# A change to a kernel

A Trainium2 kernel in raw Bass. Each change is traced through the code before it is run; then its result is given, and at the end why.

## The inputs

From the reference program:

~~~python
kernel_name = 'mk_dlrm_tower_d1_rec_r8_a2a0cf'
~~~

The reference program's inputs, by name, type and shape:

~~~text
dense_ctx: float32 [2048, 16]
ids: int32 [2048, 32]
tbl_0: float32 [12500, 16]
tbl_1: float32 [1250, 16]
tbl_2: float32 [125000, 16]
tbl_3: float32 [1000, 16]
tbl_4: float32 [1000, 16]
tbl_5: float32 [1250, 16]
tbl_6: float32 [125000, 16]
tbl_7: float32 [1250, 16]
tbl_8: float32 [12500, 16]
tbl_9: float32 [1000, 16]
tbl_10: float32 [125000, 16]
tbl_11: float32 [1250, 16]
tbl_12: float32 [125000, 16]
tbl_13: float32 [125000, 16]
tbl_14: float32 [1000, 16]
tbl_15: float32 [1250, 16]
tbl_16: float32 [125000, 16]
tbl_17: float32 [1250, 16]
tbl_18: float32 [125000, 16]
tbl_19: float32 [125000, 16]
tbl_20: float32 [125000, 16]
tbl_21: float32 [1000, 16]
tbl_22: float32 [125000, 16]
tbl_23: float32 [1250, 16]
tbl_24: float32 [125000, 16]
tbl_25: float32 [12500, 16]
tbl_26: float32 [1250, 16]
tbl_27: float32 [1000, 16]
tbl_28: float32 [1000, 16]
tbl_29: float32 [1000, 16]
tbl_30: float32 [1000, 16]
tbl_31: float32 [1250, 16]
W_top1: float32 [208, 512]
b_top1: float32 [512]
W_top2: float32 [512, 256]
b_top2: float32 [256]
W_top3: float32 [256, 1]
L0_rec_W0: float32 [32, 32, 64]
L0_rec_W1: float32 [32, 64, 64]
L0_rec_W2: float32 [32, 64, 64]
~~~

## The kernel

This version passes the check below.

~~~python
from contextlib import ExitStack
import concourse.bass as bass
from concourse import mybir
F32 = mybir.dt.float32
BF16 = mybir.dt.bfloat16
I32 = mybir.dt.int32
ALU = mybir.AluOpType
ACT = mybir.ActivationFunctionType
AX = mybir.AxisListType
P = 128
B, M, D, H = 2048, 32, 16, 64
G = B // P
N = 512
DC = N // P
CHUNKS = D // DC
PAIRS = CHUNKS // 2
MQ = M // 4
HH = H // 32
KT = MQ * HH
ZU = 4
BLOCKS = KT // ZU
ZS = 2 * BLOCKS
T0 = 4
XS = 4
LG = 2 * PAIRS
BY_POOL = {(s, BLOCKS - 1, 1) for s in range(3)}
ZPG = LG * ZS - len(BY_POOL)
UPG = LG * BLOCKS
XPG = LG * 2 * HH
ROWS = 2 * M
SQ = M // 2
PARTS = 3
STACK = [(0, 0), (1, 0), (2, 0), (0, 1), (1, 1), (0, 2)]
F1, F2 = 512, 256
DMA = 16
ACC0, ACC1, ACC2 = (0, 1), (2, 0), (1, 2)
def build(nc, dense_t, ids, tables, w0_a, w0_b, w0_squares, w1, w2, wt1, bt1, wt2, bt2, wt3, out):
    x0_dram = nc.dram_tensor("x0_scratch", [ROWS, CHUNKS, N], F32, kind="Internal").ap()
    sq_dram = nc.dram_tensor("squares_scratch", [PARTS, SQ, CHUNKS, N], BF16, kind="Internal").ap()
    ctx = ExitStack()
    with ctx:
        def sb(name, shape, dt=F32):
            return ctx.enter_context(nc.sbuf_tensor(name, shape, dt))
        def sem(name):
            return ctx.enter_context(nc.semaphore(name))
        ident = sb("ident", [P, P])
        idx = sb("idx", [P, M], I32)
        looked_up = sb("looked_up", [P, M * D])
        x0_t = sb("x0_t", [P, N])
        sq_rest = sb("sq_rest", [SQ * CHUNKS, N])
        sq_parts = sb("sq_parts", [SQ * CHUNKS, PARTS, N], BF16)
        x0_b = sb("x0_b", [P, PAIRS, MQ, 2, N])
        xk_pool = sb("xk_pool", [P, N])
        l0_rep = sb("l0_rep", [P, 2, N])
        l0_z = sb("l0_z", [P, PAIRS, T0, 2, N])
        l0_sq = sb("l0_sq", [len(STACK) * SQ, PAIRS, 2, N], BF16)
        z = sb("z", [P, ZS, ZU, N])
        w0_s = sb("w0_s", [P, T0, H])
        w0_t = z[:, 0, 0, 0:T0 * H].rearrange("p (t k) -> p t k", t=T0)
        w_sq = sb("w_sq", [len(STACK) * SQ, H], BF16)
        w_sq_rest = sb("w_sq_rest", [len(STACK) * SQ, H])
        w_sq_parts = sb("w_sq_parts", [len(STACK) * SQ, PARTS, H], BF16)
        w_cin = sb("w_cin", [P, 2, KT, H])
        wt1_s = sb("wt1_s", [P, 2, F1])
        wt2_s = sb("wt2_s", [P, F1 // P, F2])
        wt3_s = sb("wt3_s", [P, F2 // P])
        bt1_s = sb("bt1_s", [P, F1 // P])
        bt2_s = sb("bt2_s", [P, F2 // P])
        zsum = sb("zsum", [P, DC * P])
        zvec = sb("zvec", [P, 3, P])
        zcross = sb("zcross", [P, 2, P])
        mlp_in = sb("mlp_in", [P, 2, P])
        mlp_zvec = [(0, 0, 0), (1, 64, 0), (2, 0, 1)]
        dense_s = mlp_in[H:H + D, 1]
        h1 = sb("h1", [P, F1 // P, P])
        h2 = sb("h2", [P, F2 // P, P])
        y_s = sb("y_s", [1, P])
        acc = ctx.enter_context(nc.psum_tensor("acc", [P, 3, N], F32))
        xk = ctx.enter_context(nc.psum_tensor("xk", [P, XS, N], F32))
        stage = ctx.enter_context(nc.psum_tensor("stage", [P, N], F32))
        weights_loaded = sem("weights_loaded")
        ident_zero = sem("ident_zero")
        ident_ready = sem("ident_ready")
        w0_ready = sem("w0_ready")
        idx_loaded = sem("idx_loaded")
        rows_looked_up = sem("rows_looked_up")
        x0_transposed = sem("x0_transposed")
        x0_in_sbuf = sem("x0_in_sbuf")
        x0_stored = sem("x0_stored")
        sq_first = sem("sq_first")
        sq_second = sem("sq_second")
        sq_left = sem("sq_left")
        sq_third = sem("sq_third")
        sq_stored = sem("sq_stored")
        sq_loaded = [sem(f"sq_loaded{p}") for p in range(PAIRS)]
        w_sq_steps = sem("w_sq_steps")
        w_sq_loaded = sem("w_sq_loaded")
        z0_loaded = [sem(f"z0_loaded{p}") for p in range(PAIRS)]
        rep_loaded = sem("rep_loaded")
        x0b_loaded = [sem(f"x0b_loaded{p}") for p in range(PAIRS)]
        l0_products = sem("l0_products")
        l0_done = sem("l0_done")
        xk_ready = sem("xk_ready")
        xk_pool_ready = sem("xk_pool_ready")
        z_by_pool = sem("z_by_pool")
        z_ready = sem("z_ready")
        z_used = sem("z_used")
        acc0_taken = sem("acc0_taken")
        acc1_taken = sem("acc1_taken")
        zvec_ready = sem("zvec_ready")
        zcross_ready = sem("zcross_ready")
        mlp_in_ready = sem("mlp_in_ready")
        dense_loaded = sem("dense_loaded")
        h1_done = sem("h1_done")
        h1_ready = sem("h1_ready")
        h2_done = sem("h2_done")
        h2_ready = sem("h2_ready")
        y_done = sem("y_done")
        y_ready = sem("y_ready")
        out_stored = sem("out_stored")
        steps_of_sync = sem("steps_of_sync")
        steps_of_pool = sem("steps_of_pool")
        weight_loads = [
            (w0_s, w0_a), (w0_t, w0_b), (w_sq_rest, w0_squares), (w_cin[:, 0], w1), (w_cin[:, 1], w2), (wt1_s[:, 0], wt1[0:P]),
            (wt2_s, wt2), (wt3_s, wt3), (bt1_s, bt1), (bt2_s, bt2),
        ]
        WEIGHTS = DMA * (len(weight_loads) + 1)
        Z0_LOADS = 6
        REP_LOADS = 4
        X0B_LOADS = 4
        def made(s, j, c):
            at = (s, j, c)
            return sum(b <= at and b not in BY_POOL for b in
                       [(i, k, e) for i in range(LG) for k in range(BLOCKS) for e in range(2)])
        def by_pool(s):
            return sum(b[0] <= s for b in BY_POOL)
        block = ctx.enter_context(nc.Block())
        @block.sync
        def _(sp):
            def load_idx(g):
                sp.dma_start(idx[:], ids[bass.ds(g, 1)].rearrange("g r m -> (g r) m")).then_inc(idx_loaded, DMA)
            def store_x0():
                for first in (0, M):
                    dst = x0_dram[first:first + M].rearrange("m c n -> (m c) n")
                    sp.dma_start(dst, x0_t[:]).then_inc(x0_stored, DMA)
            def store_squares():
                sp.dma_start(sq_dram.rearrange("p m c n -> (m c) p n"), sq_parts[:]).then_inc(sq_stored, DMA)
            def load_squares():
                for p in range(PAIRS):
                    for w in range(PARTS):
                        first, count = STACK.index((0, w)), PARTS - w
                        src = sq_dram[0:count, :, 2 * p:2 * p + 2].rearrange("p m c n -> (p m) c n")
                        dst = l0_sq[SQ * first:SQ * (first + count), p]
                        sp.dma_start(dst, src).then_inc(sq_loaded[p], DMA)
            def load_z0(pair):
                rows = x0_dram[:, 2 * pair:2 * pair + 2]
                row = CHUNKS * N
                for j in range(4):
                    shifted = rows[j + 1:j + 1 + M]
                    tiles = T0 if j < 3 else T0 - 1
                    src = bass.AP(shifted.tensor, shifted.offset, [[row, M], [4 * row, tiles], [1, 2 * N]])
                    dst = l0_z[32 * j:32 * j + 32, pair, 0:tiles].rearrange("p t c n -> p t (c n)")
                    sp.dma_start(dst, src).then_inc(z0_loaded[pair], DMA)
                for first in (96, 96 + SQ):
                    sp.dma_start(l0_z[first:first + SQ, pair, T0 - 1], rows[SQ:M]).then_inc(z0_loaded[pair], DMA)
            def load_rep(pair):
                for j in range(4):
                    sp.dma_start(l0_rep[32 * j:32 * j + 32], x0_dram[0:M, 2 * pair:2 * pair + 2]).then_inc(rep_loaded, DMA)
            def load_x0b(pair):
                for j in range(4):
                    first = x0_dram[j:j + 1, 2 * pair:2 * pair + 2]
                    src = bass.AP(first.tensor, first.offset, [[0, 32], [4 * CHUNKS * N, MQ], [1, 2 * N]])
                    dst = x0_b[32 * j:32 * j + 32, pair].rearrange("p m c n -> p m (c n)")
                    sp.dma_start(dst, src).then_inc(x0b_loaded[pair], DMA)
            def load_dense(g):
                sp.dma_start(dense_s, dense_t[bass.ds(g, 1)].rearrange("g d r -> (g d) r")).then_inc(dense_loaded, DMA)
            def iteration(g, front, lookup, mlp):
                def wait(semaphore, value):
                    sp.wait_ge(semaphore, value)
                    sp.sem_inc(steps_of_sync, 1)
                def dense():
                    if mlp:
                        wait(h1_done, g)
                    load_dense(g)
                if not front:
                    dense()
                    return
                wait(rep_loaded, 2 * REP_LOADS * DMA * (g + 1))
                for p in range(PAIRS):
                    wait(z0_loaded[p], Z0_LOADS * DMA * (g + 1))
                    wait(x0b_loaded[p], X0B_LOADS * DMA * (g + 1))
                wait(x0_in_sbuf, g + 2)
                store_x0()
                wait(x0_stored, 2 * DMA * (g + 2))
                wait(l0_done, 2 * g + 1)
                load_rep(0)
                load_z0(0)
                wait(l0_done, 2 * g + 2)
                load_z0(1)
                wait(sq_third, g + 2)
                for p in range(PAIRS):
                    wait(sq_loaded[p], PARTS * DMA * (g + 1))
                store_squares()
                wait(sq_stored, DMA * (g + 2))
                load_squares()
                wait(l0_products, 4 * g + 6)
                load_rep(1)
                dense()
                for p in range(PAIRS):
                    wait(z_ready, ZPG * g + made(2 + p, BLOCKS - 1, 1))
                    if (2 + p, BLOCKS - 1, 1) in BY_POOL:
                        wait(z_by_pool, len(BY_POOL) * g + by_pool(2 + p))
                    load_x0b(p)
                if lookup is not None:
                    wait(rows_looked_up, M * DMA * (g + 3))
                    if lookup:
                        load_idx(g + 3)
            load_idx(0)
            for dst, src in weight_loads:
                sp.dma_start(dst[:], src).then_inc(weights_loaded, DMA)
            sp.dma_start(wt1_s[0:H + D, 1], wt1[P:]).then_inc(weights_loaded, DMA)
            sp.wait_ge(rows_looked_up, M * DMA)
            load_idx(1)
            sp.wait_ge(w_sq_steps, 4)
            for w in range(PARTS):
                rows = slice(SQ * STACK.index((0, w)), SQ * (STACK.index((0, w)) + PARTS - w))
                sp.dma_start(w_sq[rows], w_sq_parts[rows, w]).then_inc(w_sq_loaded, DMA)
            sp.wait_ge(x0_in_sbuf, 1)
            store_x0()
            sp.wait_ge(x0_stored, 2 * DMA)
            load_rep(0)
            load_z0(0)
            sp.wait_ge(sq_third, 1)
            store_squares()
            load_x0b(0)
            sp.wait_ge(sq_stored, DMA)
            load_squares()
            load_z0(1)
            sp.wait_ge(l0_products, 2)
            load_rep(1)
            load_x0b(1)
            sp.wait_ge(rows_looked_up, 2 * M * DMA)
            load_idx(2)
            iteration(0, True, True, False)
            with sp.Fori(1, G - 3) as g:
                iteration(g, True, True, True)
            iteration(G - 3, True, False, True)
            iteration(G - 2, True, None, True)
            iteration(G - 1, False, None, True)
        @block.gpsimd
        def _(pool):
            def look_up(fields):
                for m in fields:
                    pool.indirect_dma_start(
                        out=looked_up[:, m * D:(m + 1) * D], out_offset=None, in_=tables[m],
                        in_offset=bass.IndirectOffsetOnAxis(ap=idx[:, m:m + 1], axis=0),
                    ).then_inc(rows_looked_up, DMA)
            def products(g, pair):
                pool.wait_ge(rep_loaded, REP_LOADS * DMA * (2 * g + pair + 1))
                pool.wait_ge(z0_loaded[pair], Z0_LOADS * DMA * (g + 1))
                for c in range(2):
                    nc.gpsimd.tensor_tensor(
                        l0_z[:, pair, :, c], l0_z[:, pair, :, c], l0_rep[:, c].unsqueeze(1).to_broadcast([P, T0, N]), ALU.mult,
                    ).then_inc(l0_products, 1)
            def cin_block(g, s, fresh=False):
                j, pair = BLOCKS - 1, s % PAIRS
                pool.wait_ge(x0b_loaded[pair], X0B_LOADS * DMA * (g + 1))
                pool.wait_ge(xk_pool_ready, len(BY_POOL) * g + by_pool(s))
                if not (fresh and s == 0):
                    pool.wait_ge(z_used, UPG * g + BLOCKS * s)
                nc.gpsimd.tensor_tensor(
                    z[:, 2 * j + 1], x0_b[:, pair, MQ - ZU:MQ, 1],
                    xk_pool[:].unsqueeze(1).to_broadcast([P, ZU, N]), ALU.mult,
                ).then_inc(z_by_pool, 1)
            def iteration(g, front, lookup, fresh=False):
                quarter = M // 4
                cin_block(g, 0, fresh)
                if lookup:
                    pool.wait_ge(idx_loaded, DMA * (g + 3))
                    pool.wait_ge(x0_transposed, g + 2)
                    pool.sem_inc(steps_of_pool, 1)
                    look_up(range(0, 2 * quarter))
                cin_block(g, 1)
                if front:
                    products(g + 1, 0)
                cin_block(g, 2)
                if lookup:
                    look_up(range(2 * quarter, 3 * quarter))
                if front:
                    products(g + 1, 1)
                if lookup:
                    look_up(range(3 * quarter, M))
            nc.gpsimd.memset(ident[:], 0.0).then_inc(ident_zero, 1)
            pool.wait_ge(ident_zero, 1)
            nc.gpsimd.affine_select(
                out=ident[:], in_=ident[:], compare_op=ALU.not_equal, fill=1.0, base=0,
                pattern=[[-1, P]], channel_multiplier=1,
            ).then_inc(ident_ready, 1)
            pool.wait_ge(idx_loaded, DMA)
            look_up(range(M))
            pool.wait_ge(x0_transposed, 1)
            pool.wait_ge(idx_loaded, 2 * DMA)
            look_up(range(M))
            iteration(0, True, True, fresh=True)
            with pool.Fori(1, G - 2) as g:
                iteration(g, True, True)
            iteration(G - 2, True, False)
            iteration(G - 1, False, False)
        @block.tensor
        def _(pe):
            def transposes(g):
                pe.wait_ge(rows_looked_up, M * DMA * (g + 1))
                by_coord = looked_up[:].rearrange("p (mc q) -> p q mc", q=DC)
                for q in range(DC):
                    last = nc.tensor.transpose(stage[:, q * P:(q + 1) * P], by_coord[:, q], ident[:])
                last.then_inc(x0_transposed, 1)
            def layer0(g, pair):
                to = acc[:, ACC0[pair]]
                pe.wait_ge(l0_products, 4 * g + 2 * pair + 2)
                for t in range(T0):
                    for c in range(2):
                        nc.tensor.matmul(
                            to[64 * c:64 * c + H], w0_s[:, t], l0_z[:, pair, t, c], start=(t == 0), stop=False)
                pe.wait_ge(sq_loaded[pair], PARTS * DMA * (g + 1))
                for c in range(2):
                    last = nc.tensor.matmul(
                        to[64 * c:64 * c + H], w_sq[:], l0_sq[:, pair, c], start=False, stop=True)
                last.then_inc(l0_done, 1)
            def contract(g, s):
                layer, pair = 1 + s // PAIRS, s % PAIRS
                to = acc[:, (ACC0, ACC1, ACC2)[layer][pair]]
                for j in range(BLOCKS):
                    pe.wait_ge(z_ready, ZPG * g + made(s, j, 1))
                    if (s, j, 1) in BY_POOL:
                        pe.wait_ge(z_by_pool, len(BY_POOL) * g + by_pool(s))
                    for u in range(ZU):
                        k = j * ZU + u
                        for c in range(2):
                            last = nc.tensor.matmul(
                                to[64 * c:64 * c + H], w_cin[:, layer - 1, k], z[:, 2 * j + c, u],
                                start=(k == 0), stop=(k == KT - 1),
                            )
                    last.then_inc(z_used, 1)
            def mlp1(g, staged):
                pe.wait_ge(mlp_in_ready, g + 1)
                pe.wait_ge(dense_loaded, DMA * (g + 1))
                pe.wait_ge(x0_in_sbuf, staged)
                pe.wait_ge(sq_first, staged)
                for i in range(F1 // P):
                    cols = slice(i * P, (i + 1) * P)
                    nc.tensor.matmul(stage[:, cols], wt1_s[:, 0, cols], mlp_in[:, 0], start=True, stop=False)
                    last = nc.tensor.matmul(
                        stage[:, cols], wt1_s[0:H + D, 1, cols], mlp_in[0:H + D, 1], start=False, stop=True)
                last.then_inc(h1_done, 1)
            def mlp2(g):
                pe.wait_ge(h1_ready, g + 1)
                for i in range(F2 // P):
                    cols = slice(i * P, (i + 1) * P)
                    for k in range(F1 // P):
                        last = nc.tensor.matmul(stage[:, cols], wt2_s[:, k, cols], h1[:, k], start=(k == 0), stop=(k == F1 // P - 1))
                last.then_inc(h2_done, 1)
            def mlp3(g):
                pe.wait_ge(h2_ready, g + 1)
                for k in range(F2 // P):
                    last = nc.tensor.matmul(stage[0:1, 0:P], wt3_s[:, k:k + 1], h2[:, k], start=(k == 0), stop=(k == F2 // P - 1))
                last.then_inc(y_done, 1)
            def iteration(g, front, mlp):
                if not (isinstance(g, int) and g < 2):
                    pe.wait_ge(y_ready, g - 1)
                if front and mlp:
                    transposes(g + 1)
                if mlp:
                    pe.wait_ge(acc1_taken, 3 * g)
                contract(g, 0)
                if front and not mlp:
                    transposes(g + 1)
                pe.wait_ge(xk_ready, XPG * g + 4)
                pe.wait_ge(acc0_taken, 3 * g + 1)
                contract(g, 1)
                if mlp:
                    mlp1(g - 1, g + 2 if front else G)
                pe.wait_ge(xk_ready, XPG * g + 8)
                pe.wait_ge(acc1_taken, 3 * g + 1)
                contract(g, 2)
                if mlp:
                    mlp2(g - 1)
                if front:
                    pe.wait_ge(xk_ready, XPG * g + 16)
                    pe.wait_ge(acc1_taken, 3 * g + 2)
                    layer0(g + 1, 0)
                pe.wait_ge(xk_ready, XPG * g + 12)
                pe.wait_ge(acc0_taken, 3 * g + 2)
                contract(g, 3)
                if mlp:
                    mlp3(g - 1)
                if front:
                    pe.wait_ge(acc0_taken, 3 * g + 3)
                    layer0(g + 1, 1)
            pe.wait_ge(ident_ready, 1)
            transposes(0)
            pe.wait_ge(w0_ready, 2)
            pe.wait_ge(w_sq_loaded, PARTS * DMA)
            pe.wait_ge(weights_loaded, WEIGHTS)
            layer0(0, 0)
            layer0(0, 1)
            iteration(0, True, False)
            with pe.Fori(1, G - 1) as g:
                iteration(g, True, True)
            iteration(G - 1, False, True)
            pe.wait_ge(y_ready, G - 1)
            mlp1(G - 1, G)
            mlp2(G - 1)
            mlp3(G - 1)
        @block.scalar
        def _(act):
            def x0_out(g):
                act.wait_ge(x0_transposed, g + 1)
                if not (isinstance(g, int) and g == 0):
                    act.wait_ge(x0_stored, 2 * DMA * g)
                    act.wait_ge(sq_stored, DMA * g)
                nc.scalar.activation(x0_t[:], stage[:], ACT.Copy).then_inc(x0_in_sbuf, 1)
                some = stage[0:SQ * CHUNKS]
                nc.scalar.activation(sq_rest[:], some, ACT.Square)
                nc.scalar.activation(sq_parts[:, 0], some, ACT.Square).then_inc(sq_first, 1)
            def second_part(g):
                act.wait_ge(sq_left, g + 1)
                nc.scalar.activation(sq_parts[:, 1], sq_rest[:], ACT.Copy).then_inc(sq_second, 1)
            def xk_tiles(g, s, bank, wait_source, first=False):
                wait_source()
                for h in range(HH):
                    for c in range(2):
                        slot = 2 * h + c
                        if not first:
                            act.wait_ge(z_ready, ZPG * g + made(s - 1, 2 * h + 1, c))
                        src = acc[64 * c + 32 * h:64 * c + 32 * h + 32, bank]
                        for q in range(4):
                            last = nc.scalar.activation(xk[32 * q:32 * q + 32, slot], src, ACT.Relu)
                        last.then_inc(xk_ready, 1)
                        if (s % LG, BLOCKS - 1, c) in BY_POOL and h == HH - 1:
                            if not first:
                                act.wait_ge(z_by_pool, len(BY_POOL) * g + by_pool(s - 1))
                            for q in range(4):
                                last = nc.scalar.activation(xk_pool[32 * q:32 * q + 32], src, ACT.Relu)
                            last.then_inc(xk_pool_ready, 1)
            def after_layer0(g, pair):
                return lambda: act.wait_ge(l0_done, 2 * g + pair + 1)
            def after_step(g, s):
                return lambda: act.wait_ge(z_used, UPG * g + BLOCKS * (s + 1))
            def take(g, layer):
                if not (isinstance(g, int) and g == 0 and layer == 0):
                    act.wait_ge(zvec_ready, 3 * g + layer)
                nc.scalar.activation(zsum[:], acc[:, (ACC0, ACC1, ACC2)[layer][0]], ACT.Relu).then_inc(acc0_taken, 1)
            def cross(g):
                act.wait_ge(zvec_ready, 3 * g + 3)
                if not (isinstance(g, int) and g == 0):
                    act.wait_ge(mlp_in_ready, g)
                for layer, first, tile in mlp_zvec:
                    other = H - first
                    last = nc.scalar.activation(zcross[first:first + H, tile], zvec[other:other + H, layer], ACT.Copy)
                last.then_inc(zcross_ready, 1)
            def h1_out(g):
                act.wait_ge(h1_done, g + 1)
                if not (isinstance(g, int) and g == 0):
                    act.wait_ge(h2_done, g)
                for i in range(F1 // P):
                    last = nc.scalar.activation(h1[:, i], stage[:, i * P:(i + 1) * P], ACT.Relu, bias=bt1_s[:, i:i + 1])
                last.then_inc(h1_ready, 1)
            def h2_out(g):
                act.wait_ge(h2_done, g + 1)
                if not (isinstance(g, int) and g == 0):
                    act.wait_ge(y_done, g)
                for i in range(F2 // P):
                    last = nc.scalar.activation(h2[:, i], stage[:, i * P:(i + 1) * P], ACT.Relu, bias=bt2_s[:, i:i + 1])
                last.then_inc(h2_ready, 1)
            def y_out(g):
                act.wait_ge(y_done, g + 1)
                if not (isinstance(g, int) and g == 0):
                    act.wait_ge(out_stored, DMA * g)
                nc.scalar.activation(y_s[:], stage[0:1, 0:P], ACT.Copy).then_inc(y_ready, 1)
                act.wait_ge(y_ready, g + 1)
                act.dma_start(out[bass.ds(g, 1)].rearrange("g r one -> (g one) r"), y_s[:]).then_inc(out_stored, DMA)
            def iteration(g, front, mlp):
                if front and mlp:
                    x0_out(g + 1)
                xk_tiles(g, 1, ACC0[1], after_layer0(g, 1))
                if front and not mlp:
                    x0_out(g + 1)
                take(g, 0)
                if mlp:
                    cross(g - 1)
                if front:
                    second_part(g + 1)
                xk_tiles(g, 2, ACC1[0], after_step(g, 0))
                take(g, 1)
                xk_tiles(g, 3, ACC1[1], after_step(g, 1))
                if mlp:
                    h1_out(g - 1)
                if front:
                    xk_tiles(g, 4, ACC0[0], after_layer0(g + 1, 0))
                act.wait_ge(z_used, UPG * g + 3 * BLOCKS)
                take(g, 2)
                if mlp:
                    h2_out(g - 1)
                    y_out(g - 1)
            x0_out(0)
            second_part(0)
            act.wait_ge(weights_loaded, WEIGHTS)
            xk_tiles(0, 0, ACC0[0], after_layer0(0, 0), first=True)
            iteration(0, True, False)
            iteration(1, True, True)
            with act.Fori(2, G - 1) as g:
                iteration(g, True, True)
            iteration(G - 1, False, True)
            cross(G - 1)
            h1_out(G - 1)
            h2_out(G - 1)
            y_out(G - 1)
            act.wait_ge(out_stored, DMA * G)
        @block.vector
        def _(dve):
            def products(g, s, j, c, fresh):
                if (s, j, c) in BY_POOL:
                    return
                pair, h, m0 = s % PAIRS, (j * ZU) // MQ, (j * ZU) % MQ
                if s < PAIRS and j == 0:
                    dve.wait_ge(x0b_loaded[pair], X0B_LOADS * DMA * (g + 1))
                if j % (BLOCKS // HH) == 0:
                    dve.wait_ge(xk_ready, XPG * g + 2 * HH * s + 2 * h + c + 1)
                if c == 0 and not (fresh and s == 0):
                    dve.wait_ge(z_used, UPG * g + BLOCKS * (s - 1) + j + 1)
                nc.vector.tensor_tensor(
                    z[:, 2 * j + c], x0_b[:, pair, m0:m0 + ZU, c],
                    xk[:, 2 * h + c].unsqueeze(1).to_broadcast([P, ZU, N]), ALU.mult,
                ).then_inc(z_ready, 1)
            def add_up(g, layer):
                dve.wait_ge(acc0_taken, 3 * g + layer + 1)
                nc.vector.scalar_tensor_tensor(
                    zsum[:], acc[:, (ACC0, ACC1, ACC2)[layer][1]], 0.0, zsum[:], ALU.max, ALU.add,
                ).then_inc(acc1_taken, 1)
            def add_coordinates(g, layer):
                dve.wait_ge(acc1_taken, 3 * g + layer + 1)
                nc.vector.tensor_reduce(
                    zvec[:, layer], zsum[:].rearrange("p (c r) -> p r c", c=DC), AX.X, ALU.add,
                ).then_inc(zvec_ready, 1)
            def add_chunks(g):
                dve.wait_ge(zcross_ready, g + 1)
                if not (isinstance(g, int) and g == 0):
                    dve.wait_ge(h1_done, g)
                for layer, first, tile in mlp_zvec:
                    rows = slice(first, first + H)
                    last = nc.vector.tensor_tensor(mlp_in[rows, tile], zvec[rows, layer], zcross[rows, tile], ALU.add)
                last.then_inc(mlp_in_ready, 1)
            def what_is_left(g):
                dve.wait_ge(sq_first, g + 1)
                nc.vector.tensor_tensor(sq_rest[:], sq_rest[:], sq_parts[:, 0], ALU.subtract).then_inc(sq_left, 1)
            def third_part(g):
                dve.wait_ge(sq_second, g + 1)
                nc.vector.tensor_tensor(sq_parts[:, 2], sq_rest[:], sq_parts[:, 1], ALU.subtract).then_inc(sq_third, 1)
            def finish(g):
                dve.wait_ge(z_used, UPG * (g + 1))
                add_up(g, 2)
                add_coordinates(g, 2)
            def iteration(g, fresh=False, front=True):
                for s in range(LG):
                    for j in range(BLOCKS):
                        for c in range(2):
                            products(g, s, j, c, fresh)
                        if (s, j) == (0, 1) and not fresh:
                            finish(g - 1)
                        if (s, j) == (0 if not fresh else 1, 3) and front:
                            what_is_left(g + 1)
                        if (s, j) == (1, 1):
                            dve.wait_ge(xk_ready, XPG * g + 8)
                            dve.wait_ge(xk_pool_ready, len(BY_POOL) * g + by_pool(1))
                            add_up(g, 0)
                        if (s, j) == (1, 2) and not fresh:
                            add_chunks(g - 1)
                        if (s, j) == (1, 3):
                            if not fresh:
                                dve.wait_ge(mlp_in_ready, g)
                            add_coordinates(g, 0)
                        if (s, j) == (2, 0) and front:
                            third_part(g + 1)
                        if (s, j) == (3, 0):
                            dve.wait_ge(xk_ready, XPG * g + 16)
                            add_up(g, 1)
                        if (s, j) == (3, 1):
                            add_coordinates(g, 1)
            dve.wait_ge(weights_loaded, WEIGHTS)
            nc.vector.tensor_tensor(w0_s[:, 0:T0 - 1], w0_s[:, 0:T0 - 1], w0_t[:, 0:T0 - 1], ALU.add).then_inc(w0_ready, 1)
            pairs = slice(0, P - SQ)
            nc.vector.tensor_tensor(w0_s[pairs, T0 - 1], w0_s[pairs, T0 - 1], w0_t[pairs, T0 - 1], ALU.add).then_inc(w0_ready, 1)
            nc.vector.tensor_copy(w_sq_parts[:, 0], w_sq_rest[:]).then_inc(w_sq_steps, 1)
            dve.wait_ge(w_sq_steps, 1)
            nc.vector.tensor_tensor(w_sq_rest[:], w_sq_rest[:], w_sq_parts[:, 0], ALU.subtract).then_inc(w_sq_steps, 1)
            dve.wait_ge(w_sq_steps, 2)
            nc.vector.tensor_copy(w_sq_parts[:, 1], w_sq_rest[:]).then_inc(w_sq_steps, 1)
            dve.wait_ge(w_sq_steps, 3)
            nc.vector.tensor_tensor(w_sq_parts[:, 2], w_sq_rest[:], w_sq_parts[:, 1], ALU.subtract).then_inc(w_sq_steps, 1)
            what_is_left(0)
            third_part(0)
            for pair in range(PAIRS):
                dve.wait_ge(rep_loaded, REP_LOADS * DMA * (pair + 1))
                dve.wait_ge(z0_loaded[pair], Z0_LOADS * DMA)
                for c in range(2):
                    nc.vector.tensor_tensor(
                        l0_z[:, pair, :, c], l0_z[:, pair, :, c], l0_rep[:, c].unsqueeze(1).to_broadcast([P, T0, N]), ALU.mult,
                    ).then_inc(l0_products, 1)
            dve.wait_ge(w0_ready, 2)
            iteration(0, fresh=True)
            iteration(1)
            with dve.Fori(2, G - 1) as g:
                iteration(g)
            iteration(G - 1, front=False)
            finish(G - 1)
            add_chunks(G - 1)
def kernel(dense_ctx, ids, W_top1, b_top1, W_top2, b_top2, W_top3, L0_rec_W0, L0_rec_W1, L0_rec_W2, **tables):
    import concourse.bacc as bacc
    import numpy as np
    from concourse.bass_utils import run_bass_kernel_spmd
    w0 = np.asarray(L0_rec_W0)
    j, m, t = np.meshgrid(np.arange(4), np.arange(M), np.arange(T0), indexing="ij")
    other = (m + 4 * t + j + 1) % M
    other = np.where((other == (m + M // 2) % M) & (m >= SQ), m, other)
    squares = np.tile(np.arange(SQ), len(STACK))
    def tiles(w):
        w = np.asarray(w).reshape(MQ, 4, HH, 32, H)
        return np.ascontiguousarray(w.transpose(1, 3, 2, 0, 4).reshape(P, KT, H))
    arrays = {
        "dense_t": np.ascontiguousarray(np.asarray(dense_ctx).reshape(G, P, D).transpose(0, 2, 1)),
        "ids": np.asarray(ids).reshape(G, P, M),
        "w0_a": np.ascontiguousarray(w0[m, other].reshape(P, T0, H)),
        "w0_b": np.ascontiguousarray(w0[other, m].reshape(P, T0, H)),
        "w0_squares": np.ascontiguousarray(w0[squares, squares]),
        "w1": tiles(L0_rec_W1),
        "w2": tiles(L0_rec_W2),
        "wt1": np.asarray(W_top1),
        "bt1": np.ascontiguousarray(np.asarray(b_top1).reshape(F1 // P, P).T),
        "wt2": np.ascontiguousarray(np.asarray(W_top2).reshape(F1 // P, P, F2).transpose(1, 0, 2)),
        "bt2": np.ascontiguousarray(np.asarray(b_top2).reshape(F2 // P, P).T),
        "wt3": np.ascontiguousarray(np.asarray(W_top3).reshape(F2 // P, P).T),
    }
    for f in range(M):
        arrays[f"tbl_{f}"] = np.asarray(tables[f"tbl_{f}"])
    nc = bacc.Bacc("TRN2", target_bir_lowering=False, num_devices=1)
    dram = {
        name: nc.dram_tensor(name, a.shape, mybir.dt.from_np(a.dtype), kind="ExternalInput").ap()
        for name, a in arrays.items()
    }
    out = nc.dram_tensor("y", (G, P, 1), F32, kind="ExternalOutput").ap()
    table_aps = [dram.pop(f"tbl_{f}") for f in range(M)]
    build(nc, tables=table_aps, out=out, **dram)
    r = run_bass_kernel_spmd(nc, [arrays], core_ids=[0])
    return r.results[0]["y"].reshape(B, 1)
~~~

## The check

Each version is built for the chip and then run in the instruction-level simulator with its race detector on. The run must end, and the outputs must be finite and agree with the reference within bounds. A version can fail by a data race, a semaphore race, a deadlock, NaN or inf, wrong values, a read of memory that it has not written, or a refusal by the build. The simulator fills memory that was never written with NaN and refuses most reads of bytes that still belong to an earlier tile.

## Change 1, to the kernel above

~~~diff
--- before.py
+++ after.py
@@ -57,6 +57,7 @@
         z = sb("z", [P, ZS, ZU, N])
         w0_s = sb("w0_s", [P, T0, H])
         w0_t = z[:, 0, 0, 0:T0 * H].rearrange("p (t k) -> p t k", t=T0)
+        l0_rep_1 = z[:, ZS - 1, 0:2]
         w_sq = sb("w_sq", [len(STACK) * SQ, H], BF16)
         w_sq_rest = sb("w_sq_rest", [len(STACK) * SQ, H])
         w_sq_parts = sb("w_sq_parts", [len(STACK) * SQ, PARTS, H], BF16)
@@ -97,7 +98,7 @@
         w_sq_loaded = sem("w_sq_loaded")
         z0_loaded = [sem(f"z0_loaded{p}") for p in range(PAIRS)]
         rep_loaded = sem("rep_loaded")
-        x0b_loaded = [sem(f"x0b_loaded{p}") for p in range(PAIRS)]
+        x0b_loaded = [[sem(f"x0b_loaded{p}_{i}") for i in range(2)] for p in range(PAIRS)]
         l0_products = sem("l0_products")
         l0_done = sem("l0_done")
         xk_ready = sem("xk_ready")
@@ -163,15 +164,18 @@
                     sp.dma_start(dst, src).then_inc(z0_loaded[pair], DMA)
                 for first in (96, 96 + SQ):
                     sp.dma_start(l0_z[first:first + SQ, pair, T0 - 1], rows[SQ:M]).then_inc(z0_loaded[pair], DMA)
-            def load_rep(pair):
+            def load_rep(pair, to=l0_rep):
                 for j in range(4):
-                    sp.dma_start(l0_rep[32 * j:32 * j + 32], x0_dram[0:M, 2 * pair:2 * pair + 2]).then_inc(rep_loaded, DMA)
+                    sp.dma_start(to[32 * j:32 * j + 32], x0_dram[0:M, 2 * pair:2 * pair + 2]).then_inc(rep_loaded, DMA)
             def load_x0b(pair):
-                for j in range(4):
-                    first = x0_dram[j:j + 1, 2 * pair:2 * pair + 2]
-                    src = bass.AP(first.tensor, first.offset, [[0, 32], [4 * CHUNKS * N, MQ], [1, 2 * N]])
-                    dst = x0_b[32 * j:32 * j + 32, pair].rearrange("p m c n -> p m (c n)")
-                    sp.dma_start(dst, src).then_inc(x0b_loaded[pair], DMA)
+                half = MQ // 2
+                for i in range(2):
+                    for j in range(4):
+                        row = 4 * half * i + j
+                        first = x0_dram[row:row + 1, 2 * pair:2 * pair + 2]
+                        src = bass.AP(first.tensor, first.offset, [[0, 32], [4 * CHUNKS * N, half], [1, 2 * N]])
+                        dst = x0_b[32 * j:32 * j + 32, pair, half * i:half * (i + 1)].rearrange("p m c n -> p m (c n)")
+                        sp.dma_start(dst, src).then_inc(x0b_loaded[pair][i], DMA)
             def load_dense(g):
                 sp.dma_start(dense_s, dense_t[bass.ds(g, 1)].rearrange("g d r -> (g d) r")).then_inc(dense_loaded, DMA)
             def iteration(g, front, lookup, mlp):
@@ -188,7 +192,8 @@
                 wait(rep_loaded, 2 * REP_LOADS * DMA * (g + 1))
                 for p in range(PAIRS):
                     wait(z0_loaded[p], Z0_LOADS * DMA * (g + 1))
-                    wait(x0b_loaded[p], X0B_LOADS * DMA * (g + 1))
+                    for i in range(2):
+                        wait(x0b_loaded[p][i], X0B_LOADS * DMA * (g + 1))
                 wait(x0_in_sbuf, g + 2)
                 store_x0()
                 wait(x0_stored, 2 * DMA * (g + 2))
@@ -232,15 +237,14 @@
             load_z0(0)
             sp.wait_ge(sq_third, 1)
             store_squares()
-            load_x0b(0)
+            load_rep(1, l0_rep_1)
+            load_z0(1)
             sp.wait_ge(sq_stored, DMA)
             load_squares()
-            load_z0(1)
-            sp.wait_ge(l0_products, 2)
-            load_rep(1)
-            load_x0b(1)
+            load_x0b(0)
             sp.wait_ge(rows_looked_up, 2 * M * DMA)
             load_idx(2)
+            load_x0b(1)
             iteration(0, True, True, False)
             with sp.Fori(1, G - 3) as g:
                 iteration(g, True, True, True)
@@ -264,7 +268,7 @@
                     ).then_inc(l0_products, 1)
             def cin_block(g, s, fresh=False):
                 j, pair = BLOCKS - 1, s % PAIRS
-                pool.wait_ge(x0b_loaded[pair], X0B_LOADS * DMA * (g + 1))
+                pool.wait_ge(x0b_loaded[pair][1], X0B_LOADS * DMA * (g + 1))
                 pool.wait_ge(xk_pool_ready, len(BY_POOL) * g + by_pool(s))
                 if not (fresh and s == 0):
                     pool.wait_ge(z_used, UPG * g + BLOCKS * s)
@@ -273,23 +277,20 @@
                     xk_pool[:].unsqueeze(1).to_broadcast([P, ZU, N]), ALU.mult,
                 ).then_inc(z_by_pool, 1)
             def iteration(g, front, lookup, fresh=False):
-                quarter = M // 4
                 cin_block(g, 0, fresh)
                 if lookup:
                     pool.wait_ge(idx_loaded, DMA * (g + 3))
                     pool.wait_ge(x0_transposed, g + 2)
                     pool.sem_inc(steps_of_pool, 1)
-                    look_up(range(0, 2 * quarter))
+                    look_up(range(0, M // 2))
                 cin_block(g, 1)
                 if front:
                     products(g + 1, 0)
                 cin_block(g, 2)
                 if lookup:
-                    look_up(range(2 * quarter, 3 * quarter))
+                    look_up(range(M // 2, M))
                 if front:
                     products(g + 1, 1)
-                if lookup:
-                    look_up(range(3 * quarter, M))
             nc.gpsimd.memset(ident[:], 0.0).then_inc(ident_zero, 1)
             pool.wait_ge(ident_zero, 1)
             nc.gpsimd.affine_select(
@@ -301,6 +302,7 @@
             pool.wait_ge(x0_transposed, 1)
             pool.wait_ge(idx_loaded, 2 * DMA)
             look_up(range(M))
+            pool.wait_ge(l0_products, 4)
             iteration(0, True, True, fresh=True)
             with pool.Fori(1, G - 2) as g:
                 iteration(g, True, True)
@@ -367,13 +369,11 @@
             def iteration(g, front, mlp):
                 if not (isinstance(g, int) and g < 2):
                     pe.wait_ge(y_ready, g - 1)
-                if front and mlp:
+                if front:
                     transposes(g + 1)
                 if mlp:
                     pe.wait_ge(acc1_taken, 3 * g)
                 contract(g, 0)
-                if front and not mlp:
-                    transposes(g + 1)
                 pe.wait_ge(xk_ready, XPG * g + 4)
                 pe.wait_ge(acc0_taken, 3 * g + 1)
                 contract(g, 1)
@@ -480,11 +480,9 @@
                 act.wait_ge(y_ready, g + 1)
                 act.dma_start(out[bass.ds(g, 1)].rearrange("g r one -> (g one) r"), y_s[:]).then_inc(out_stored, DMA)
             def iteration(g, front, mlp):
-                if front and mlp:
+                if front:
                     x0_out(g + 1)
                 xk_tiles(g, 1, ACC0[1], after_layer0(g, 1))
-                if front and not mlp:
-                    x0_out(g + 1)
                 take(g, 0)
                 if mlp:
                     cross(g - 1)
@@ -522,8 +520,8 @@
                 if (s, j, c) in BY_POOL:
                     return
                 pair, h, m0 = s % PAIRS, (j * ZU) // MQ, (j * ZU) % MQ
-                if s < PAIRS and j == 0:
-                    dve.wait_ge(x0b_loaded[pair], X0B_LOADS * DMA * (g + 1))
+                if s < PAIRS and c == 0 and j < 2:
+                    dve.wait_ge(x0b_loaded[pair][j], X0B_LOADS * DMA * (g + 1))
                 if j % (BLOCKS // HH) == 0:
                     dve.wait_ge(xk_ready, XPG * g + 2 * HH * s + 2 * h + c + 1)
                 if c == 0 and not (fresh and s == 0):
@@ -599,12 +597,12 @@
             nc.vector.tensor_tensor(w_sq_parts[:, 2], w_sq_rest[:], w_sq_parts[:, 1], ALU.subtract).then_inc(w_sq_steps, 1)
             what_is_left(0)
             third_part(0)
-            for pair in range(PAIRS):
+            for pair, replicated in enumerate((l0_rep, l0_rep_1)):
                 dve.wait_ge(rep_loaded, REP_LOADS * DMA * (pair + 1))
                 dve.wait_ge(z0_loaded[pair], Z0_LOADS * DMA)
                 for c in range(2):
                     nc.vector.tensor_tensor(
-                        l0_z[:, pair, :, c], l0_z[:, pair, :, c], l0_rep[:, c].unsqueeze(1).to_broadcast([P, T0, N]), ALU.mult,
+                        l0_z[:, pair, :, c], l0_z[:, pair, :, c], replicated[:, c].unsqueeze(1).to_broadcast([P, T0, N]), ALU.mult,
                     ).then_inc(l0_products, 1)
             dve.wait_ge(w0_ready, 2)
             iteration(0, fresh=True)
~~~

### Trace

1. Hunks in order.
 - `l0_rep_1 = z[:, ZS - 1, 0:2]`: a new name for z slot 7, units 0 and 1, shape [128, 2, 512].
 - `x0b_loaded` becomes [pair][half].
 - `load_rep` takes a destination, still incrementing `rep_loaded`.
 - `load_x0b` issues 8 DMAs, 4 per half.
 - Sync `iteration` waits on both halves.
 - Sync prologue: the wait `l0_products, 2` goes, `load_rep(1, l0_rep_1)` and `load_z0(1)` move up, and the `load_x0b` calls move down.
 - Pool `cin_block` waits on half 1; lookups are regrouped in two halves; `pool.wait_ge(l0_products, 4)` is added.
 - PE and ACT `iteration(0)`: `transposes(1)` and `x0_out(1)` move first.
 - DVE waits per half at j = 0 and 1; the layer-0 prologue products read `l0_rep` or `l0_rep_1`.

2. Constants: MQ=8, KT=16, BLOCKS=4, ZS=8, LG=4, ZPG=29, UPG=16, REP_LOADS·DMA=64, X0B_LOADS·DMA=64.

3. Alias `l0_rep_1`. Does anything write slot 7 before DVE has read it? `w0_t` is slot 0. Slot 7 is `2 * j + 1` with j=3, whose first writer is Pool `cin_block(0, 0, fresh)`. Pool now passes `pool.wait_ge(l0_products, 4)` first. Before Pool's own `products`, only DVE increments that semaphore, two per pair, so 4 means that both prologue pairs have finished. DVE's own write to slot 7 comes at s=3, later still. The alias is covered by that line. The operand shape after `[:, c]` is [128, 512], broadcast as before.

4. `load_x0b` halves. For i=1, j=2 the row is 16+2=18 and the destination is `x0_b[64:96, pair, 4:8]`; the element at m=4 is field 4·4+2=18, as in the old layout. Each semaphore gets 4·16=64 per group. DVE uses m0 = 0, 4, 0, 4 for j = 0..3, waiting on half 0 at j=0 and half 1 at j=1. Pool reads `MQ - ZU:MQ`, which is half 1. The source has 32·4 runs of 1024 floats, with partition in dim 0. Reload in `iteration(g)` still follows `z_ready` and `z_by_pool`. Counts and bytes agree.

5. Sync prologue. The removed `sp.wait_ge(l0_products, 2)` had two effects: it kept `l0_rep` from being overwritten, and it held the second load group until DVE had passed its first `rep_loaded` wait. The alias replaces the first. Does anything replace the second?
 - Order now: `load_rep(0)` (4 DMAs, +16 each on `rep_loaded`), `load_z0(0)`, `sp.wait_ge(sq_third, 1)`, `store_squares()`, `load_rep(1, l0_rep_1)` (4 more, +16 each on the same `rep_loaded`).
 - `sq_third` comes from DVE `third_part(0)`, which needs `sq_second` and, before it, `sq_left`. That chain starts from ACT's reads of `stage`. None of it waits for `rep_loaded`, and DVE executes `third_part(0)` before its first `rep_loaded` wait.
 - So at the issue of `load_rep(1, ...)`, `load_rep(0)` may still be in flight.

6. The reader. For pair 0 DVE runs `dve.wait_ge(rep_loaded, REP_LOADS * DMA * (pair + 1))`, which is 64, out of 128 that can arrive. Example: three DMAs of group 0 have landed (48), the fourth has posted 8, and group 1 has posted 8: the value is 64 while partitions of `l0_rep` may be missing. Could queue order close this? The Trainium skill's DMA page says that completion is not FIFO per issuing engine, and that two DMAs in flight on one semaphore can fill the count for an earlier one. SP issues both groups, so queue order is no guarantee.

7. Could the neighbouring wait close it? The next line is `z0_loaded[pair] >= 96`. The six `load_z0(0)` DMAs were issued after `load_rep(0)`, but they have another semaphore, and their completion does not name the earlier DMAs as finished. `sq_loaded` and `x0_stored` are not waited by DVE there either. The wait at 64 therefore can be met by different increments, and pair 0's multiplication by `l0_rep` is not ordered with its load.

8. The same test elsewhere. Pair 1's wait at 128 is the whole sum, sound. In steady state, `load_rep(0)` follows `wait(rep_loaded, 128·(g+1))`, and `load_rep(1)` follows `wait(l0_products, 4 * g + 6)`, which Pool reaches only after its wait for the first group; those stay sound. `z0_loaded` is per pair, and `x0b_loaded` per pair and half, so moving those loads mixes nothing.

9. Moved `transposes(1)`. Does it overwrite `stage` while ACT still reads it? PE first ran `layer0(0, ·)`, needing `l0_products` 2 and 4; DVE gives these after `sq_third`, after `what_is_left(0)` waited for `sq_first`, the last ACT read of `stage`. Closed. ACT's early `x0_out(1)` waits `x0_stored` 32 and `sq_stored` 16; the store followed `sq_third`, so DVE has finished with `sq_rest`.

10. Deadlock? `x0_transposed` 2 needs `rows_looked_up` 1024. Pool issues those lookups after `x0_transposed` 1 and `idx_loaded` 32, before its new wait. `l0_products` 4 needs DMAs that Sync issues after `sq_third` only. Sync then waits `rows_looked_up` 1024 before `load_idx(2)`, and no cycle forms. In Pool's loop the last quarter of lookups only moves earlier; all still follow `idx_loaded` and `x0_transposed`, and `idx` is reloaded only after `rows_looked_up, M * DMA * (g + 3)`.

11. Weighing. One fault stands: two groups of DMAs in flight share `rep_loaded` while DVE waits for the intermediate 64. It sits in the prologue, before any output. The reads of `l0_rep` follow DVE's wait for 64, so the semaphore finding ranks ahead of a data race. With the race detector on, the forecast is a semaphore race at DVE's first `rep_loaded` wait.

Verdict before the run: it fails with a semaphore race (chance of passing: 7 in 100).

### Result

The version failed with a semaphore race.

~~~text
SemaphoreRace: SP (I-86) increments semaphore 120:rep_loaded from 64 to 80 and is not ordered after DVE (I-2378)'s wait for it >= 64, which can be met by SP (I-74) (incremented it to 16), SP (I-75) (incremented it to 32), SP (I-76) (incremented it to 48), SP (I-77) (incremented it to 64) and also by SP (I-75) (incremented it to 32), SP (I-76) (incremented it to 48), SP (I-77) (incremented it to 64) and this update: on hardware the wait may pass after either.
~~~

## Trying a fix

Steps 5 and 6 found it: on `rep_loaded`, I-74 to I-77 are `load_rep(0)`, and SP I-86 is a load of `load_rep(1, l0_rep_1)` that can fill DVE I-2378's wait for 64. Each pair needs its own semaphore, as `z0_loaded` has; a restored wait would undo the overlap.

~~~diff
--- before.py
+++ after.py
@@ -98,5 +98,5 @@
         w_sq_loaded = sem("w_sq_loaded")
         z0_loaded = [sem(f"z0_loaded{p}") for p in range(PAIRS)]
-        rep_loaded = sem("rep_loaded")
+        rep_loaded = [sem(f"rep_loaded{p}") for p in range(PAIRS)]
         x0b_loaded = [[sem(f"x0b_loaded{p}_{i}") for i in range(2)] for p in range(PAIRS)]
         l0_products = sem("l0_products")
@@ -167,5 +167,5 @@
             def load_rep(pair, to=l0_rep):
                 for j in range(4):
-                    sp.dma_start(to[32 * j:32 * j + 32], x0_dram[0:M, 2 * pair:2 * pair + 2]).then_inc(rep_loaded, DMA)
+                    sp.dma_start(to[32 * j:32 * j + 32], x0_dram[0:M, 2 * pair:2 * pair + 2]).then_inc(rep_loaded[pair], DMA)
             def load_x0b(pair):
                 half = MQ // 2
@@ -190,6 +190,6 @@
                     dense()
                     return
-                wait(rep_loaded, 2 * REP_LOADS * DMA * (g + 1))
                 for p in range(PAIRS):
+                    wait(rep_loaded[p], REP_LOADS * DMA * (g + 1))
                     wait(z0_loaded[p], Z0_LOADS * DMA * (g + 1))
                     for i in range(2):
@@ -261,5 +261,5 @@
                     ).then_inc(rows_looked_up, DMA)
             def products(g, pair):
-                pool.wait_ge(rep_loaded, REP_LOADS * DMA * (2 * g + pair + 1))
+                pool.wait_ge(rep_loaded[pair], REP_LOADS * DMA * (g + 1))
                 pool.wait_ge(z0_loaded[pair], Z0_LOADS * DMA * (g + 1))
                 for c in range(2):
@@ -599,5 +599,5 @@
             third_part(0)
             for pair, replicated in enumerate((l0_rep, l0_rep_1)):
-                dve.wait_ge(rep_loaded, REP_LOADS * DMA * (pair + 1))
+                dve.wait_ge(rep_loaded[pair], REP_LOADS * DMA)
                 dve.wait_ge(z0_loaded[pair], Z0_LOADS * DMA)
                 for c in range(2):
~~~

Each `rep_loaded[p]` gains 64 per group, and Sync waits for 64·(g+1) on both before it issues the next group, so no increment can stand in for a counted one. DVE waits for 64 per pair and Pool for 64·(g+1), which match. The new risk is one more semaphore and a fault elsewhere in the reordered prologue that the first stop hid; the moved `transposes(1)` and `x0_out(1)` look ordered, so a pass is likely. Chance of passing: 88 in 100.

The patched version passed the check.

The run confirms that separate counts per pair remove the reported race, and that no second fault shows in the simulator; the patched version was not run on a chip. The patch cures the fault: each wait of DVE for 64 now counts one group alone. It costs one more semaphore and gives up no part of the change and no overlap. The code shows no other place to mend. The hunks of change 1 passed together, so none is proven alone.

## Why change 1 failed

The rule is in the Trainium skill's DMA page: two DMAs in flight on one semaphore can fill each other's count. In the version before, `sp.wait_ge(l0_products, 2)` protected these lines: DVE had passed its first wait before any fifth increment was issued.

Whether a chip would then multiply by `l0_rep` rows that have not landed was not run. The next wait, on `z0_loaded[pair]`, may hide it, because by the same page a semaphore increment lands only after every earlier write from its DMA engine.

The trace in hindsight. Steps 5 and 6 decided it. Step 7 denied that `z0_loaded[0]` at 96 orders the earlier loads. The message concerns only the wait at 64 and does not decide that, and step 7 did not weigh that the increments are strongly ordered on each DMA engine, so its last clause is too strong for a chip.

Step 10 is false in "DMAs that Sync issues after `sq_third` only": `load_rep(0)` and `load_z0(0)` are issued before that wait, and the later loads also sit behind `rows_looked_up` 512, `w_sq_steps` 4, `x0_in_sbuf` 1 and `x0_stored` 32. No cycle follows, since Pool's first lookups and DVE's weight steps precede them.

The failing run did not judge the alias in slot 7, the halved `x0b_loaded` or the moved transposes. The patched version keeps all three and passed, which bears out steps 3, 4 and 9 as far as the check reaches.

To carry over. When a wait is removed because its buffer hazard has been aliased away, check whether it also kept two groups of DMAs on one semaphore apart. A wait for an intermediate count needs the later group's increments ordered after that wait or after the increments that it counts; otherwise the wait has to take the whole sum, or the later group needs a semaphore of its own.
